# A change to a kernel

A Trainium2 kernel in raw Bass. Each change is traced through the code before it is run; then its result is given, and at the end why.

## The inputs

From the reference program:

~~~python
kernel_name = 'mk_seq_postln_d2_jaxref_r8_f668f7'
~~~

The reference program's inputs, by name, type and shape:

~~~text
L0_attn_inp: float32 [16, 256, 128]
L0_attn_W_in: float32 [128, 512]
L0_attn_conv_w: float32 [4, 1, 256]
L0_attn_conv_b: float32 [256]
L0_attn_W_x: float32 [256, 32]
L0_attn_W_dt: float32 [256, 256]
L0_attn_b_dt: float32 [256]
L0_attn_W_out: float32 [256, 128]
L0_attn_A: float32 [256, 16]
L0_attn_D: float32 [256]
L0_ffn_w_gate: float32 [352, 128]
L0_ffn_w_up: float32 [352, 128]
L0_ffn_w_down: float32 [128, 352]
L1_attn_Wq: float32 [128, 128]
L1_attn_Wk: float32 [128, 128]
L1_attn_Wv: float32 [128, 128]
L1_attn_Wo: float32 [128, 128]
L1_attn_lambda_q1: float32 [8]
L1_attn_lambda_k1: float32 [8]
L1_attn_lambda_q2: float32 [8]
L1_attn_lambda_k2: float32 [8]
L1_attn_ln_w: float32 [16]
L1_attn_ln_b: float32 [16]
L1_ffn_k0: bool [256, 512]
L1_ffn_k1: bool [512, 512]
L1_ffn_k2: bool [512, 128]
L1_ffn_s0: float32 []
L1_ffn_s1: float32 []
L1_ffn_s2: float32 []
~~~

## The kernel

This version passes the check below. Parts that the changes do not touch are left out, as marked.

~~~python
import math
from contextlib import ExitStack
import concourse.bass as bass
from concourse import mybir
ALU = mybir.AluOpType
ACT = mybir.ActivationFunctionType
AX = mybir.AxisListType
F32 = mybir.dt.float32
BF16 = mybir.dt.bfloat16
I32 = mybir.dt.int32
U8 = mybir.dt.uint8
P = 128
BATCH, SEQ, DM = 16, 256, 128
TILES = BATCH * SEQ // P
GT = 4
GTOK = GT * P
GROUPS = TILES // GT
DI, NS, TAPS = 256, 16, 4
CH = DI // P
LN_EPS = 1e-5
def layout(sizes):
    at, out = 0, {}
    for name, n in sizes:
        out[name] = (at, at + n)
        at += n
    return out, at
MAMBA_COLS, MAMBA_N = layout([
    ("w_in", 2 * DI), ("w_x", CH * 2 * NS), ("w_dt", CH * DI), ("w_out", CH * DM),
    ("conv_r", TAPS * DI), ("conv_b", CH), ("b_dt", CH), ("skip", CH), ("decay", CH * NS),
])
HID = 352
QB = 16
FFN_N = 2 * 3 * DM + HID
ATT_COLS, ATT_N = layout([
    ("wqkv", 3 * DM), ("wo", DM), ("cos", 2 * DM), ("sin", 2 * DM), ("lam", 32), ("lnwc", 1), ("lnbc", 1),
])
HEADS = 8
ATT_RING = 3
STACK, MAX_ROW = 72, 96
KB_N = (2 + 4) * 512 + 4 * DM
LAMBDA_INIT = 0.8 - 0.6 * math.exp(-0.3 * 12)
def wait(eng, sem, value):
    if not (isinstance(value, int) and value <= 0):
        eng.wait_ge(sem, value)
def min_group(a, b):
    return min(a, b) if isinstance(a, int) else a
class Ctx:
    pass
def layer_norm_stats(dve, nc, r, stats, mv, veps, chain, base):
    tiles = r.shape[1]
    for j in range(tiles):
        last = nc.vector.bn_stats(stats[:, j, :], r[:, j, :])
    last.then_inc(chain, 1)
    dve.wait_ge(chain, base + 1)
    nc.vector.tensor_copy(veps[:, 0:1], stats[:, 0, 0:1])
    for j in range(tiles):
        last = nc.vector.bn_aggr(mv[:, j, :], stats[:, j, :])
    last.then_inc(chain, 1)
    dve.wait_ge(chain, base + 2)
def normalize_tiles(nc, out, r, mv, rstd, done):
    for j in range(r.shape[1]):
        last = nc.vector.tensor_scalar(out[:, j, :], r[:, j, :], mv[:, j, 0:1], rstd[:, j:j + 1],
                                       ALU.subtract, ALU.mult)
# ... lines 64 to 73 stand in the diff
        def sb(name, shape, dt=F32):
            return ctx.enter_context(nc.sbuf_tensor("m_" + name, shape, dt))
        def ps(name, shape, dt=F32):
            return ctx.enter_context(nc.psum_tensor("m_" + name, shape, dt))
        def sem(name):
            return ctx.enter_context(nc.semaphore("m_" + name))
        def col(name):
            a, b = MAMBA_COLS[name]
            return k.mprm[:, a:b]
        w_in, w_x, w_dt, w_out = col("w_in"), col("w_x"), col("w_dt"), col("w_out")
        conv_r, conv_b, b_dt, skip, decay = (col(x) for x in ("conv_r", "conv_b", "b_dt", "skip", "decay"))
        ident = k.ident[:]
        center = sb("center", [P, P])
        wk = sb("wk", [P, TAPS, DI])
        wz = sb("wz", [P, DI])
        diag = sb("diag", [P, CH, P])
        xT = sb("xT", [P, 2, SEQ + 3])
        zraw = sb("zraw", [P, CH, GTOK])
        gate = sb("gate", [P, CH, GTOK])
        u = sb("u", [P, 2, CH, GTOK])
        bcs = sb("bcs", [2 * NS, GTOK])
        sp_a = sb("sp_a", [P, CH, GTOK])
        sp_r = sb("sp_r", [P, CH, GTOK])
        delta = sb("delta", [P, 2, CH, GTOK])
        du = sb("du", [P, 2, CH, GTOK])
        Bt = sb("Bt", [P, NS, GTOK])
        Ct = sb("Ct", [P, NS, GTOK])
        dBu = sb("dBu", [P, RD, GTOK])
        hS = sb("hS", [P, RS, GTOK])
        hC = sb("hC", [P, RH, GTOK])
        yg = sb("yg", [P, CH, GTOK])
        r = sb("r", [P, GT, P])
        stats = sb("stats", [P, GT, 6])
# ... lines 107 to 112 stand in the diff
        half_ready = sem("half_ready")
        zeros_ready = sem("zeros_ready")
        center_ready = sem("center_ready")
        diag_ready = sem("diag_ready")
        wcent_done = sem("wcent_done")
        wk_ready = sem("wk_ready")
        wz_ready = sem("wz_ready")
        x_turned = sem("x_turned")
        xT_ready = sem("xT_ready")
        conv_done = sem("conv_done")
        u_ready = sem("u_ready")
        z_done = sem("z_done")
        z_took = sem("z_took")
        gate_ready = sem("gate_ready")
        bc_done = sem("bc_done")
        bc_took = sem("bc_took")
        bc_out = sem("bc_out")
        b_in = [sem(f"b_in{q}") for q in range(NQ)]
        c_in = [sem(f"c_in{q}") for q in range(NQ)]
        dt_done = sem("dt_done")
        sp_step = sem("sp_step")
        delta_ready = sem("delta_ready")
        du_ready = sem("du_ready")
        decay_ready = sem("decay_ready")
        drive_ready = sem("drive_ready")
        scan_ready = sem("scan_ready")
        hcd_ready = sem("hcd_ready")
        hcp_ready = sem("hcp_ready")
        acc_done = sem("acc_done")
        y_step = sem("y_step")
        out_ready = sem("out_ready")
# ... lines 144 to 149 stand in the diff
        def on_dve(n, i):
            return UNITS * n + i - on_pool(n, i)
        def dram_rows(m, row):
            return k.bcd[m % 2, row:row + QS, :].unsqueeze(0).broadcast_to([P, QS, GTOK])
        block = ctx.enter_context(nc.Block())
        @block.sync
        def _(sp):
            for m in range(GROUPS):
                sp.wait_ge(bc_took, m + 1)
                sp.dma_start(k.bcd[m % 2], bcs[:]).then_inc(bc_out, 16)
                sp.wait_ge(bc_out, 16 * (m + 1))
                for q in range(NQ):
                    last = 2 * QS * (q + 1)
                    wait(sp, drive_ready, UNITS * (m - 1) + last)
                    sp.dma_start(Bt[:, QS * q:QS * q + QS, :], dram_rows(m, QS * q)).then_inc(b_in[q], 16)
                    if m:
                        wait(sp, hcd_ready, on_dve(m - 1, last))
                        wait(sp, hcp_ready, on_pool(m - 1, last))
                    sp.dma_start(Ct[:, QS * q:QS * q + QS, :], dram_rows(m, NS + QS * q)).then_inc(c_in[q], 16)
# ... lines 169 to 192 stand in the diff
                nc.vector.tensor_tensor(du[:, m % 2, c], delta[:, m % 2, c], u[:, m % 2, c],
                                        ALU.mult).then_inc(du_ready, 1)
            def leave(m):
                dve.wait_ge(acc_done, UNITS * (m + 1))
                dve.wait_ge(gate_ready, m + 1)
                for c in range(CH):
# ... lines 199 to 204 stand in the diff
                    in1=pp[1][:], op0=ALU.mult, op1=ALU.add).then_inc(r_ready, 1)
            def stat(m):
# ... lines 207 to 216 stand in the diff
                nc.vector.memset(a[:], 0.0).then_inc(zeros_ready, 1)
            dve.wait_ge(k.mprm_loaded, 16)
            dve.wait_ge(wz_ready, 1)
            for t in range(TAPS):
                nc.vector.tensor_tensor(wk[:, t], pp[1][:, 0:DI], conv_r[:, DI * t:DI * t + DI],
                                        ALU.mult).then_inc(wk_ready, 1)
            for c in range(CH):
                nc.vector.tensor_scalar(diag[:, c], ident, skip[:, c:c + 1], None, ALU.mult).then_inc(diag_ready, 1)
            for c in range(CH):
                drive_factor(0, c)
            dve.wait_ge(k.x_loaded, 16)
            for n in range(GROUPS + 1):
                for i in range(UNITS):
                    if n < GROUPS:
                        scan(n, i)
                        if i and not POOL_C[i - 1]:
                            times_c(n, i - 1)
                    if i == 1 and n >= 1:
                        leave(n - 1)
                    if i == 21 and n >= 1:
                        residual(n - 1)
                    if i == 23 and n >= 1:
                        stat(n - 1)
# ... lines 240 to 246 stand in the diff
        @block.scalar
        def _(act):
            def took_xT(m):
                act.wait_ge(x_turned, m + 1)
                nc.scalar.activation(xT[:, :, 1:SEQ + 1], pp[0][:].rearrange("p (a b) -> p a b", a=2),
                                     ACT.Copy).then_inc(xT_ready, 1)
            def took_z(m, c):
                act.wait_ge(z_done, CH * m + c + 1)
                nc.scalar.activation(zraw[:, c], pp[c][:], ACT.Copy).then_inc(z_took, 1)
            def silus(m):
                for c in range(CH):
                    act.wait_ge(conv_done, CH * m + c + 1)
                    wait(act, y_step, CH * (m - 1))
                    nc.scalar.activation(u[:, m % 2, c], pp[c][:], ACT.Silu,
                                         bias=conv_b[:, c:c + 1]).then_inc(u_ready, 1)
            def gates(m):
                act.wait_ge(z_took, CH * m + CH)
                wait(act, y_step, CH * m)
                nc.scalar.activation(gate[:].rearrange("p a b -> p (a b)"), zraw[:].rearrange("p a b -> p (a b)"),
                                     ACT.Silu).then_inc(gate_ready, 1)
            def took_bc(m):
                act.wait_ge(bc_done, m + 1)
                wait(act, bc_out, 16 * m)
                nc.scalar.activation(bcs[:], pp[0][0:2 * NS, :], ACT.Copy).then_inc(bc_took, 1)
            def softplus(m, c, step):
                src = pp[1 - c]
                if step == 0:
                    act.wait_ge(dt_done, CH * m + c + 1)
                    wait(act, delta_ready, CH * (m - 1) + c + 1)
                    nc.scalar.activation(sp_r[:, c], src[:], ACT.Relu, bias=b_dt[:, c:c + 1]).then_inc(sp_step, 1)
                elif step == 1:
                    nc.scalar.activation(sp_a[:, c], src[:], ACT.Abs, bias=b_dt[:, c:c + 1]).then_inc(sp_step, 1)
                else:
                    act.wait_ge(sp_step, 7 * m + 3 * c + 2)
                    nc.scalar.activation(sp_a[:, c], sp_a[:, c], ACT.Exp, scale=-1.0).then_inc(sp_step, 1)
            def log(m):
                act.wait_ge(sp_step, 7 * m + 6)
                nc.scalar.activation(sp_a[:].rearrange("p a b -> p (a b)"), sp_a[:].rearrange("p a b -> p (a b)"),
                                     ACT.Ln, bias=1.0).then_inc(sp_step, 1)
            def decays(n, i):
                s, c = divmod(i, CH)
# ... lines 288 to 297 stand in the diff
                if i == 14:
                    took_bc(m)
                if 16 <= i < 22:
                    softplus(m, (i - 16) // 3, (i - 16) % 3)
                if i == 23:
                    log(m)
                if i == 25:
                    took_z(m, 0)
                if i == 28:
                    took_z(m, 1)
                if i == 31 and m + 1 < GROUPS:
                    took_xT(m + 1)
            act.wait_ge(zeros_ready, 1)
            took_xT(0)
# ... lines 312 to 318 stand in the diff
                for i in range(UNITS):
                    decays(n, i)
                    if n + 1 < GROUPS:
# ... lines 322 to 327 stand in the diff
                pool.wait_ge(sp_step, 7 * m + 7)
                nc.gpsimd.tensor_tensor(delta[:, m % 2, c], sp_a[:, c], sp_r[:, c], ALU.add).then_inc(delta_ready, 1)
            def drive(n, i):
                s, c = divmod(i, CH)
                g = UNITS * n + i
                if s == 0:
                    pool.wait_ge(du_ready, CH * n + c + 1)
                if s % QS == 0 and c == 0:
                    pool.wait_ge(b_in[s // QS], 16 * (n + 1))
                wait(pool, scan_ready, g - RD + 1)
                nc.gpsimd.tensor_tensor(dBu[:, g % RD], du[:, n % 2, c], Bt[:, s], ALU.mult).then_inc(drive_ready, 1)
            def times_c(n, i):
                s = i // CH
                g = UNITS * n + i
# ... lines 342 to 348 stand in the diff
                sum_delta(0, c)
            pool.wait_ge(k.x_loaded, 16)
            for n in range(GROUPS + 1):
                for i in range(UNITS):
                    if n < GROUPS:
                        drive(n, i)
                    a, b = (n, i - LAG) if i >= LAG else (n - 1, UNITS + i - LAG)
                    if 0 <= a < GROUPS and POOL_C[b]:
                        times_c(a, b)
                    if i in (26, 27) and n + 1 < GROUPS:
                        sum_delta(n + 1, i - 26)
                    if i == 29 and n >= 1:
                        pool.wait_ge(stat_chain, 3 * (n - 1) + 3)
                        nc.gpsimd.tensor_tensor(rstd[:], veps[:], k.neg_half[:, 0:GT], ALU.pow).then_inc(rstd_ready, 1)
        @block.tensor
        def _(pe):
            def mm(out, lhsT, rhs, start=True, stop=True):
                return nc.tensor.matmul(out, lhsT, rhs, start=start, stop=stop)
            def turn_x(m):
                wait(pe, z_took, CH * (m - 1) + 1)
                for j in range(GT):
                    last = nc.tensor.transpose(pp[0][:, P * j:P * j + P], k.x_all[:, GT * m + j, :], ident)
                last.then_inc(x_turned, 1)
            def conv(m, c):
                pe.wait_ge(xT_ready, m + 1)
                wait(pe, z_took, CH * m)
                for t in range(TAPS):
                    last = mm(pp[c][:], wk[:, t, P * c:P * c + P], xT[:, :, t:t + SEQ], t == 0, t == TAPS - 1)
                last.then_inc(conv_done, 1)
            def z_proj(m, c):
                if c == 0:
                    pe.wait_ge(sp_step, 7 * m + 5)
                else:
                    pe.wait_ge(sp_step, 7 * m + 2)
                    wait(pe, r_ready, m - 1)
                mm(pp[c][:], wz[:, P * c:P * c + P], xT[:, :, 1:SEQ + 1]).then_inc(z_done, 1)
            def bc_proj(m):
                pe.wait_ge(u_ready, CH * m + CH)
                for c in range(CH):
                    last = mm(pp[0][0:2 * NS, :], w_x[:, 2 * NS * c:2 * NS * c + 2 * NS], u[:, m % 2, c],
                              c == 0, c == CH - 1)
                last.then_inc(bc_done, 1)
            def dt_proj(m, mc):
                if mc:
                    pe.wait_ge(bc_took, m + 1)
                for c in range(CH):
                    last = mm(pp[1 - mc][:], w_dt[:, DI * c + P * mc:DI * c + P * mc + P], u[:, m % 2, c],
                              c == 0, c == CH - 1)
                last.then_inc(dt_done, 1)
            def accumulate(n, i):
                s, c = divmod(i, CH)
                g = UNITS * n + i
                if POOL_C[i]:
                    pe.wait_ge(hcp_ready, on_pool(n, i + 1))
                else:
                    pe.wait_ge(hcd_ready, on_dve(n, i + 1))
                if s == 0:
                    wait(pe, y_step, CH * (n - 1) + c + 1)
                if i in (SKIP_AT, SKIP_AT + 1):
                    mm(yac[c][:], diag[:, c], u[:, n % 2, c], False, False)
                mm(yac[c][:], ident, hC[:, g % RH], s == 0, s == NS - 1).then_inc(acc_done, 1)
            def project_out(m):
                pe.wait_ge(y_step, CH * m + CH)
                pe.wait_ge(sp_step, 7 * min(m + 2, GROUPS - 1) + 2)
                for j in range(GT):
                    for c in range(CH):
                        last = mm(pp[1][:, P * j:P * j + P], yg[:, c, P * j:P * j + P],
                                  w_out[:, P * c:P * c + P], c == 0, c == CH - 1)
                last.then_inc(out_ready, 1)
            def step(m, i):
                if i == 0:
                    conv(m, 0)
                if i == 2:
                    conv(m, 1)
                if i == 8:
                    bc_proj(m)
                if i == 10:
                    dt_proj(m, 0)
                if i == 12:
                    dt_proj(m, 1)
# ... lines 429 to 432 left out
                if i == 26 and m + 1 < GROUPS:
# ... lines 434 to 442 left out
            for i in range(UNITS):
# ... lines 444 to 447 left out
            for n in range(GROUPS + 1):
                for i in range(UNITS):
                    if n < GROUPS:
                        accumulate(n, i)
                    if n + 1 < GROUPS:
# ... lines 453 to 455 left out
def ffn_phase(nc, k):
# ... lines 457 to 461 left out
    with ctx:
        def sb(name, shape, dt=F32):
            return ctx.enter_context(nc.sbuf_tensor("f_" + name, shape, dt))
        def ps(name, shape, dt=F32):
            return ctx.enter_context(nc.psum_tensor("f_" + name, shape, dt))
        def sem(name):
            return ctx.enter_context(nc.semaphore("f_" + name))
        class Quant:
            def __init__(self, name, nb):
                self.nb = nb
                self.scale = sb(name + "_scale", [P, nb])
# ... lines 473 to 489 left out
        mv = sb("mv", [P, GT, 2])
        veps = sb("veps", [P, GT])
        rstd = sb("rstd", [P, GT])
# ... lines 493 to 510 left out
        norm_chain = sem("norm_chain")
        def blocks(eng, body, first=-1):
            for n in range(first, 2):
                body(n)
            with eng.Fori(2, GROUPS - 1) as n:
                body(n)
            for n in range(GROUPS - 1, GROUPS + 2):
                body(n)
        def has(n, lag):
            return not isinstance(n, int) or 0 <= n + lag < GROUPS
        def quant_front(dve, q, src, m):
# ... lines 522 to 525 left out
            nc.vector.tensor_reduce(q.scale[:], src, AX.X, ALU.max, apply_absolute_value=True).then_inc(q.front, 1)
            dve.wait_ge(q.front, b + 1)
            nc.vector.tensor_scalar(q.scale[:], q.scale[:], 1.0 / 6.0, 1e-12, ALU.mult, ALU.max).then_inc(q.front, 1)
            dve.wait_ge(q.front, b + 2)
            nc.vector.reciprocal(q.inv[:], q.scale[:]).then_inc(q.front, 1)
            dve.wait_ge(q.front, b + 3)
            nc.vector.tensor_scalar(q.inv[:], q.inv[:], 1.0 - 2.0 ** -22, None, ALU.mult).then_inc(q.front, 1)
            dve.wait_ge(q.front, b + 4)
            nc.vector.tensor_tensor(q.xs[:], src, q.inv[:].unsqueeze(2).broadcast_to([P, q.nb, QB]),
                                    ALU.mult).then_inc(q.front, 1)
# ... lines 536 to 539 left out
            nc.vector.tensor_scalar(q.magic[:], q.magic[:], 1.0, 1.5 * 2.0 ** 22, ALU.max, ALU.mult).then_inc(q.front, 1)
        def quant_middle(pool, q, m):
            pool.wait_ge(q.front, 7 * m + 7)
            nc.gpsimd.tensor_tensor(q.q[:], q.xs[:], q.magic[:], ALU.add).then_inc(q.middle, 1)
            pool.wait_ge(q.middle, 2 * m + 1)
            nc.gpsimd.tensor_tensor(q.q[:], q.q[:], q.magic[:], ALU.subtract).then_inc(q.middle, 1)
        def quant_back(dve, q, m):
            dve.wait_ge(q.middle, 2 * m + 2)
            nc.vector.tensor_tensor(q.out[:], q.q[:], q.scale[:].unsqueeze(2).broadcast_to([P, q.nb, QB]),
                                    ALU.mult).then_inc(q.back, 1)
# ... lines 550 to 568 left out
        def _(dve):
            def x_blocks(m):
                return k.x_all[:, bass.ds(GT * m, GT), :].rearrange("p a (b e) -> p (a b) e", e=QB)
# ... lines 572 to 576 left out
            def hidden(n, j):
                if has(n, 0):
                    dve.wait_ge(silu_ready, GT * n + j + 1)
                    nc.vector.tensor_tensor(hid[:, j], sg[:, j], up[j % 2][:, 0:HID], ALU.mult).then_inc(hid_ready, 1)
            def body(n):
# ... lines 582 to 588 left out
                if has(n, -2):
                    m = n - 2
                    dve.wait_ge(rstd_ready, m + 1)
                    normalize_tiles(nc, k.x_all[:, bass.ds(GT * m, GT), :], r, mv, rstd, norm_chain)
# ... lines 593 to 600 left out
                if has(n, -1):
                    m = n - 1
                    wait(dve, norm_chain, m)
                    dve.wait_ge(down_ready, GT * m + GT)
                    nc.vector.tensor_tensor(r[:], k.x_all[:, bass.ds(GT * m, GT), :], dn[:], ALU.add).then_inc(r_ready, 1)
                    dve.wait_ge(r_ready, m + 1)
                    layer_norm_stats(dve, nc, r, stats, mv, veps, stat_chain, 3 * m)
                    nc.vector.tensor_scalar(veps[:], mv[:, :, 1], LN_EPS, None, ALU.add).then_inc(stat_chain, 1)
            blocks(dve, body, 0)
            dve.wait_ge(norm_chain, GROUPS)
        @block.gpsimd
        def _(pool):
            quant_middle(pool, qx, 0)
            quant_middle(pool, qw, 0)
            def body(n):
# ... lines 616 to 619 left out
                if has(n, -1):
                    pool.wait_ge(stat_chain, 3 * (n - 1) + 3)
                    nc.gpsimd.tensor_tensor(rstd[:], veps[:], k.neg_half[:, 0:GT], ALU.pow).then_inc(rstd_ready, 1)
            blocks(pool, body, 0)
        @block.scalar
        def _(act):
            for n, dst in enumerate((wgT, wuT)):
                act.wait_ge(w_turned, n + 1)
                nc.scalar.activation(dst[:], (gp[0], up[0])[n][:, 0:HID], ACT.Copy).then_inc(w_copied, 1)
            act.wait_ge(w_turned, 3)
            for c, (_, rows) in enumerate(HC):
                last = nc.scalar.activation(wdT[0:rows, c, :], tx[0:rows, P * c:P * c + P], ACT.Copy)
            last.then_inc(w_copied, 1)
            def body(n):
# ... lines 634 to 638 left out
                if has(n, -1):
                    for j in range(GT):
# ... lines 641 to 644 left out
                        nc.scalar.activation(hqT[:, j % 2, 0:full], src[:, 0:full], ACT.Copy)
                        rows = HC[-1][1]
                        nc.scalar.activation(hqT[0:rows, j % 2, full], src[0:rows, full], ACT.Copy).then_inc(h_copied, 1)
                if has(n, 1):
                    act.wait_ge(x_turned, n + 2)
                    wait(act, up_ready, GT * (n + 1))
                    nc.scalar.activation(xqT[:], tx[:], ACT.Copy).then_inc(x_copied, 1)
            blocks(act, body)
        @block.tensor
        def _(pe):
# ... lines 655 to 657 left out
            for n, dst in enumerate((gp[0], up[0])):
                for c, (at, rows) in enumerate(HC):
                    a = (len(HC) * n + c) * DM
                    last = nc.tensor.transpose(dst[:, at:at + rows], wq[0:rows, a:a + DM], ident[0:rows, 0:rows])
                last.then_inc(w_turned, 1)
            for c, (at, rows) in enumerate(HC):
                a = 2 * len(HC) * DM + at
# ... lines 665 to 667 left out
            def body(n):
# ... lines 669 to 676 left out
                if has(n, -1):
# ... lines 678 to 681 left out
                    def turn(j):
                        wait(pe, h_copied, GT * m + j - 1)
                        for at, rows in HC:
                            last = nc.tensor.transpose(th[j % 2][0:rows, at:at + P], hq[:, j, at:at + rows], ident)
# ... lines 686 to 705 left out
def attention_phase(nc, k):
    NH, HD, MAPS, VW = HEADS, 8, 2 * HEADS, 16
    TS = SEQ // P
# ... lines 709 to 716 left out
    with ctx:
        def sb(name, shape, dt=F32):
            return ctx.enter_context(nc.sbuf_tensor("a_" + name, shape, dt))
        def ps(name, shape, dt=F32):
            return ctx.enter_context(nc.psum_tensor("a_" + name, shape, dt))
        def sem(name):
            return ctx.enter_context(nc.semaphore("a_" + name))
# ... lines 724 to 763 left out
        mv = sb("mv", [P, TS, 2])
        veps = sb("veps", [P, TS])
        rstd = sb("rstd", [P, TS])
# ... lines 767 to 809 left out
        norm_chain = sem("norm_chain")
# ... lines 811 to 844 left out
        def _(dve):
# ... lines 846 to 849 left out
            nc.vector.tensor_tensor(lam4[:], lam[:, 0:4:2, :], lam[:, 1:4:2, :], ALU.mult).then_inc(lam_chain, 1)
            dve.wait_ge(lam_chain, 1)
            nc.vector.tensor_reduce(lam2[:], lam4[:], AX.X, ALU.add).then_inc(lam_chain, 1)
            nc.vector.tensor_scalar(wo_w[:], wo, col("lnwc"), 1.0 - LAM0, ALU.mult, ALU.mult).then_inc(const_ready, 1)
            dve.wait_ge(const_ready, 2)
            nc.vector.tensor_scalar(lnb[:], lnb[:], col("lnbc"), None, ALU.mult).then_inc(const_ready, 1)
            dve.wait_ge(lam_chain, 3)
            nc.vector.scalar_tensor_tensor(out=neg_lam[:], in0=lam2[:, 0:1], scalar=-1.0, in1=lam2[:, 1:2],
                                           op0=ALU.mult, op1=ALU.add).then_inc(lam_chain, 1)
            dve.wait_ge(lam_chain, 4)
            nc.vector.tensor_scalar(neg_lam[:], neg_lam[:], -LAM0, None, ALU.add).then_inc(lam_chain, 1)
            dve.wait_ge(lam_chain, 5)
            dve.wait_ge(const_ready, 4)
            def row_max(n, i):
                m = n + 1
                q, pair = divmod(i, MAPS // 2)
# ... lines 866 to 884 left out
            def leave(m, g):
# ... lines 886 to 889 left out
                nc.vector.tensor_tensor(av[:, :, g].rearrange("p q e (j v) -> p q (e j) v", v=VW),
                                        src[:, :, 0:VW].rearrange("p (q a) v -> p q a v", q=TS),
                                        rec[:, g].rearrange("p (q a) -> p q a", q=TS).unsqueeze(3).broadcast_to(
                                            [P, TS, GM, VW]), ALU.mult).then_inc(left, 1)
            def difference(m):
# ... lines 895 to 897 left out
                nc.vector.scalar_tensor_tensor(out=o[:].rearrange("p (a j) v -> p a (j v)", j=GH), in0=pairs[:, :, 1],
                                               scalar=neg_lam[:, 0:1], in1=pairs[:, :, 0],
                                               op0=ALU.mult, op1=ALU.add).then_inc(o_ready, 1)
            def mean_square(m):
                dve.wait_ge(osq_ready, m + 1)
                wait(dve, rms_chain, 2 * m)
                nc.vector.tensor_reduce(ms[:], osq[:], AX.X, ALU.add).then_inc(ms_ready, 1)
            def head_norm(m):
                dve.wait_ge(rms_chain, 2 * m + 2)
                wait(dve, o_turned, m)
                nc.vector.tensor_tensor(on[:].rearrange("p q (h v) -> p (q h) v", v=VW), o[:],
                                        rms[:].unsqueeze(2).broadcast_to([P, TS * NH, VW]), ALU.mult).then_inc(on_ready, 1)
            def residual(m):
                wait(dve, norm_chain, m)
                dve.wait_ge(out_done, m + 1)
                nc.vector.tensor_tensor(r[:], k.x_all[:, bass.ds(TS * m, TS), :],
                                        ma[:, 0:SEQ].rearrange("p (a b) -> p a b", a=TS), ALU.add).then_inc(r_ready, 1)
                dve.wait_ge(r_ready, m + 1)
                layer_norm_stats(dve, nc, r, stats, mv, veps, stat_chain, 3 * m)
                nc.vector.tensor_scalar(veps[:], mv[:, :, 1], LN_EPS, None, ALU.add).then_inc(stat_chain, 1)
            def normalize(m):
                dve.wait_ge(rstd_ready, m + 1)
                normalize_tiles(nc, k.x_all[:, bass.ds(TS * m, TS), :], r, mv, rstd, norm_chain)
            def body(n, slot):
                for i in range(MAPS):
# ... lines 923 to 926 left out
                    if i == 8 and has(n, -3):
                        normalize(n - 3)
# ... lines 929 to 940 left out
            dve.wait_ge(norm_chain, BATCH)
        @block.gpsimd
        def _(pool):
# ... lines 944 to 947 left out
            def copy_x(m):
                nc.gpsimd.tensor_copy(xin[:], k.x_all[:, bass.ds(TS * m, TS), :]).then_inc(x_ready, 1)
            def rotate(m, s):
# ... lines 951 to 953 left out
                for t in range(TS):
                    last = nc.gpsimd.tensor_tensor(rc[:, t].rearrange("p (a c) -> p a c", a=2),
                                                   qk[:, t].rearrange("p (a c) -> p a c", a=2),
                                                   cos[:, t].unsqueeze(1).broadcast_to([P, 2, P]), ALU.mult)
                last.then_inc(rope, 1)
                for h in range(2):
                    for t in range(TS):
# ... lines 961 to 963 left out
                        for z in range(2):
                            last = nc.gpsimd.tensor_tensor(dst[:, 4 * z:4 * z + 4], src[:, 4 * z:4 * z + 4], fac, ALU.mult)
# ... lines 966 to 968 left out
                nc.gpsimd.tensor_tensor(rot[:], rc[:], rs[:], ALU.add).then_inc(rope, 1)
# ... lines 970 to 985 left out
            def body(n, slot):
                if has(n, -3):
                    pool.wait_ge(stat_chain, 3 * (n - 3) + 3)
                    nc.gpsimd.tensor_tensor(rstd[:], veps[:], k.neg_half[:, 0:TS], ALU.pow).then_inc(rstd_ready, 1)
# ... lines 990 to 1000 left out
                if has(n, -1):
                    m = n - 1
                    pool.wait_ge(ms_ready, m + 1)
                    nc.gpsimd.tensor_tensor(ms_eps[:], ms[:], eps[:], ALU.add).then_inc(rms_chain, 1)
# ... lines 1005 to 1009 left out
        def _(act):
            act.wait_ge(lam_chain, 2)
            nc.scalar.activation(lam2[:], lam2[:], ACT.Exp).then_inc(lam_chain, 1)
            def copy_sums(m, g):
                act.wait_ge(pv_done, HG * m + g + 1)
                wait(act, pv_turned, HG * (m - 1) + g + 1)
                nc.scalar.activation(pvT[:, g], pv[g][:].rearrange("p e t -> p (e t)"), ACT.Copy).then_inc(pv_copied, 1)
            def body(n, slot):
                for u in range(MAPS):
                    if has(n, 0):
# ... lines 1020 to 1023 left out
                        nc.scalar.activation(pT[:, u // 2, u % 2], s2[u % 2][:], ACT.Exp, scale=float(HD) ** -0.25).then_inc(exp_ready, 1)
                    if u == 2 and has(n, -1):
                        copy_sums(n - 1, 1)
                    if u == 3 and has(n, 2):
# ... lines 1028 to 1031 left out
                        nc.scalar.activation(qkT[:], mb[:], ACT.Copy).then_inc(split_a, 1)
                        nc.scalar.activation(part[:, 0].rearrange("p a t -> p (a t)"), mb[:], ACT.Copy).then_inc(split_a, 1)
                    if u == 5 and has(n, 2):
                        act.wait_ge(split_p, 2 * (n + 2) + 1)
                        nc.scalar.activation(part[:, 1].rearrange("p a t -> p (a t)"), res[:], ACT.Copy).then_inc(split_a, 1)
                    if u == 5 and has(n, 3):
                        act.wait_ge(x_turned, n + 4)
                        wait(act, qkv_done, 2 * (n + 3))
                        nc.scalar.activation(xT[:], ma[:, 0:SEQ], ACT.Copy).then_inc(xT_ready, 1)
                    if u == 7 and has(n, 3):
                        m = n + 3
                        for t in range(TS):
                            act.wait_ge(qkv_done, 2 * m + t + 1)
                            wait(act, v_ready, m - 2)
                            nc.scalar.activation(qkv[:, slot, t], (mb, ma)[t][:, 0:3 * P], ACT.Copy).then_inc(qkv_ready, 1)
                    if u == 9 and has(n, -2):
                        act.wait_ge(o_turned, n - 1)
                        wait(act, out_done, n - 2)
                        nc.scalar.activation(oT[:], mb[:, 0:SEQ], ACT.Copy).then_inc(oT_ready, 1)
                    if u == 10 and has(n, 0):
                        copy_sums(n, 0)
                    if u == 13 and has(n, 1):
# ... lines 1054 to 1056 left out
                        nc.scalar.activation(nmT[:], ma[:].bitcast(BF16)[0:3 * MAPS, 0:SEQ], ACT.Copy).then_inc(nmT_ready, 1)
                    if u == 14 and has(n, -1):
# ... lines 1059 to 1061 left out
                        nc.scalar.activation(osq[:], o[:], ACT.Square, scale=VW ** -0.5).then_inc(osq_ready, 1)
            blocks(act, body)
        @block.tensor
        def _(pe):
# ... lines 1066 to 1078 left out
            def maxima(n, slot, i):
                m = n + 1
                s = (slot + 1) % RING
                q, pair = divmod(i, MAPS // 2)
# ... lines 1083 to 1097 left out
            def turn_sums(m, g):
                pe.wait_ge(pv_copied, HG * m + g + 1)
                dst = pv[g][:].rearrange("p e t -> p (e t)")
                for q in range(TS):
                    for e in range(2):
                        at = SEQ * q + P * e
                        last = nc.tensor.transpose(dst[:, at:at + P], pvT[:, g, SEQ * e + P * q:SEQ * e + P * q + P], ident)
                last.then_inc(pv_turned, 1)
            def body(n, slot):
                for u in range(MAPS):
# ... lines 1108 to 1118 left out
                    if u == 2 and has(n, 2):
# ... lines 1120 to 1122 left out
                        for a in range(2):
                            for t in range(TS):
                                at = SEQ * a + P * t
                                last = nc.tensor.transpose(mb[:, at:at + P], rot[:, t, P * a:P * a + P], ident)
# ... lines 1127 to 1171 left out
def mlp_phase(nc, k, out):
# ... lines 1173 to 1175 left out
    with ctx:
        def sb(name, shape, dt=F32):
            return ctx.enter_context(nc.sbuf_tensor("b_" + name, shape, dt))
        def ps(name, shape, dt=F32):
            return ctx.enter_context(nc.psum_tensor("b_" + name, shape, dt))
        def sem(name):
            return ctx.enter_context(nc.semaphore("b_" + name))
# ... lines 1183 to 1200 left out
        mv = sb("mv", [P, GT, 2])
        veps = sb("veps", [P, GT])
        rstd = sb("rstd", [P, GT])
# ... lines 1204 to 1216 left out
        norm_chain = sem("norm_chain")
# ... lines 1218 to 1220 left out
        def blocks(eng, body):
            for n in range(-2, 2):
                body(n, n % 2)
            with eng.Fori(0, (GROUPS - 4) // 2) as i:
                body(2 * i + 2, 0)
                body(2 * i + 3, 1)
            for n in range(GROUPS - 2, GROUPS + 2):
                body(n, n % 2)
        def has(n, lag):
            return not isinstance(n, int) or 0 <= n + lag < GROUPS
# ... lines 1231 to 1244 left out
        def _(sp):
            dst = out.rearrange("b (j p) d -> p (b j) d", p=P)
            def body(n, p):
                if has(n, -2):
                    m = n - 2
                    sp.wait_ge(norm_chain, m + 1)
                    sp.dma_start(dst[:, bass.ds(GT * m, GT), :], k.x_all[:, bass.ds(GT * m, GT), :]).then_inc(stored, 16)
            blocks(sp, body)
            sp.wait_ge(stored, 16 * GROUPS)
        @block.vector
        def _(dve):
            dve.wait_ge(k.kbits_loaded, 32)
            nc.vector.tensor_scalar(w01[:, 0:F], kb[:, F:2 * F], 2.0, -1.0, ALU.mult, ALU.add).then_inc(w_ready, 1)
            nc.vector.tensor_scalar(w0b[:], kb[:, 0:F], 2.0, -1.0, ALU.mult, ALU.add).then_inc(w_ready, 1)
            nc.vector.tensor_scalar(scl2[:], scl[:, 0:2], 2.0, None, ALU.mult).then_inc(w_ready, 1)
# ... lines 1260 to 1266 left out
            def body(n, p):
                if has(n, 2):
                    wait(dve, x_turned, n + 2)
                    nc.vector.tensor_scalar(xin[:], k.x_all[:, bass.ds(GT * (n + 2), GT), :], 1.0, None,
                                            ALU.mult).then_inc(x_ready, 1)
                if isinstance(n, int) and n == -2:
                    nc.vector.tensor_scalar(w01[:, F:], kb[:, 2 * F:], 2.0, -1.0, ALU.mult, ALU.add).then_inc(w_ready, 1)
                for i in range(len(TILES_OF_BLOCK)):
# ... lines 1275 to 1278 left out
                    if tile and tile[0] is H2:
                        _, m, _, c, at = tile
                        dve.wait_ge(h2_done, at + 1)
                        wait(dve, H2.rest_ready, at - H2.ring + 1)
                        nc.vector.tensor_scalar(full_tile(H2, c), hp[c][:], scl2[:, 1:2], 0.0, ALU.mult,
                                                ALU.max).then_inc(H2.full_ready, 1)
                    if i == 6 and has(n, -2):
                        m = n - 2
                        dve.wait_ge(rstd_ready, m + 1)
                        normalize_tiles(nc, k.x_all[:, bass.ds(GT * m, GT), :], r, mv, rstd, norm_chain)
                    if i == 0 and has(n, -2):
                        m = n - 2
                        wait(dve, norm_chain, m)
                        dve.wait_ge(out_done, m + 1)
                        nc.vector.scalar_tensor_tensor(
                            out=r[:].rearrange("p a b -> p (a b)"), in0=op[:].rearrange("p a b -> p (a b)"),
                            scalar=scl[:, 2:3], in1=k.x_all[:, bass.ds(GT * m, GT), :].rearrange("p a b -> p (a b)"),
                            op0=ALU.mult, op1=ALU.add).then_inc(r_ready, 1)
                    if i == 3 and has(n, -2):
                        m = n - 2
                        dve.wait_ge(r_ready, m + 1)
                        layer_norm_stats(dve, nc, r, stats, mv, veps, stat_chain, 3 * m)
                        nc.vector.tensor_scalar(veps[:], mv[:, :, 1], LN_EPS, None, ALU.add).then_inc(stat_chain, 1)
            blocks(dve, body)
        @block.gpsimd
        def _(pool):
            def body(n, p):
                for i in range(len(TILES_OF_BLOCK)):
                    if i == 4 and has(n, -2):
                        pool.wait_ge(stat_chain, 3 * (n - 2) + 3)
                        nc.gpsimd.tensor_tensor(rstd[:], veps[:], k.neg_half[:, 0:GT], ALU.pow).then_inc(rstd_ready, 1)
                    tile = late(n, p, i, 0)
                    if tile:
                        s, m, q, c, at = tile
                        pool.wait_ge(s.high_ready, at + 1)
                        wait(pool, s.low_ready, at - s.ring + 1)
# ... lines 1315 to 1318 left out
        def _(act):
            act.wait_ge(w_ready, 3)
            def high(tile):
                s, m, p, c, at = tile
                if s is H1:
                    act.wait_ge(h1_done, at + 1)
                    wait(act, H1.rest_ready, at - H1.ring + 1)
                    nc.scalar.activation(full_tile(H1, c), gp[c % 2][:], ACT.Relu,
                                         scale=scl2[:, 0:1]).then_inc(H1.full_ready, 1)
                    wait(act, h2_done, FC * (m - 1))
                elif s is X:
                    act.wait_ge(x_turned, m + 1)
                    wait(act, X.rest_ready, m)
                    nc.scalar.activation(full_tile(X, c), tp[:], ACT.Copy).then_inc(X.full_ready, 1)
# ... lines 1333 to 1335 left out
                act.wait_ge(s.full_ready, at + 1)
                nc.scalar.activation(part_tile(s, p, c, 0), full_tile(s, c), ACT.Copy).then_inc(s.high_ready, 1)
            def middle(tile):
                s, m, p, c, at = tile
                act.wait_ge(s.rest_ready, at + 1)
                nc.scalar.activation(part_tile(s, p, c, 1), rest_tile(s, c), ACT.Copy).then_inc(s.middle_ready, 1)
# ... lines 1342 to 1405 left out
def build(nc, io, out):
    ctx = ExitStack()
    with ctx:
        k = Ctx()
        def sb(name, shape, dt=F32):
            return ctx.enter_context(nc.sbuf_tensor(name, shape, dt))
        k.x_all = sb("x_all", [P, TILES, DM])
# ... lines 1413 to 1416 left out
        k.bcd = nc.dram_tensor("bcd", [2, 2 * NS, GTOK], F32, kind="Internal").ap()
# ... lines 1418 to 1423 left out
        with nc.Block() as block:
            @block.sync
            def _(sp):
                x = io["x"].rearrange("b (j p) d -> p (b j) d", p=P)
                sp.dma_start(k.x_all[:, 0:GT], x[:, 0:GT]).then_inc(k.x0_loaded, 16)
                sp.dma_start(k.ident[:], io["ident"]).then_inc(k.ident_loaded, 16)
                sp.dma_start(k.mprm[:], io["mprm"]).then_inc(k.mprm_loaded, 16)
                sp.dma_start(k.x_all[:, GT:], x[:, GT:]).then_inc(k.x_loaded, 16)
# ... lines 1432 to 1442 left out
def kernel(**inputs):
# ... lines 1444 to 1458 left out
    mblocks = {
# ... lines 1460 to 1467 left out
        "decay": chunks(i[m + "A"]),
# ... lines 1469 to 1514 left out
~~~

## The check

Each version is built for the chip and then run in the instruction-level simulator with its race detector on. The run must end, and the outputs must be finite and agree with the reference within bounds. A version can fail by a data race, a semaphore race, a deadlock, NaN or inf, wrong values, a read of memory that it has not written, or a refusal by the build. The simulator fills memory that was never written with NaN and refuses most reads of bytes that still belong to an earlier tile.

## Change 1, to the kernel above

~~~diff
--- before.py
+++ after.py
@@ -64,10 +64,10 @@
     last.then_inc(done, 1)
 def mamba_phase(nc, k):
     UNITS = CH * NS
-    RA, RD, RH, RS = 4, 8, 8, 8
+    RA, RD, RH, RS = 4, 8, 8, 4
     LAG = 4
     NQ, QS = 4, NS // 4
-    POOL_C = [c == 1 and s % 3 != 1 for s in range(NS) for c in range(CH)]
+    POOL_C = [c == 1 and s * 9 % 16 < 9 for s in range(NS) for c in range(CH)]
     SKIP_AT = 14
     ctx = ExitStack()
     with ctx:
@@ -107,6 +107,8 @@
         mv = sb("mv", [P, GT, 2])
         veps = sb("veps", [P, GT])
         rstd = sb("rstd", [P, GT])
+        shift = sb("shift", [P, GT])
+        zero = sb("zero", [P, 2, 1])
         dA = [ps(f"dA{i}", [P, 2, SEQ]) for i in range(RA)]
         yac = [ps(f"yac{c}", [P, GTOK]) for c in range(CH)]
         pp = [ps(f"pp{i}", [P, GTOK]) for i in range(2)]
@@ -144,6 +146,7 @@
         r_ready = sem("r_ready")
         stat_chain = sem("stat_chain")
         rstd_ready = sem("rstd_ready")
+        shift_ready = sem("shift_ready")
         norm_chain = sem("norm_chain")
         def on_pool(n, i):
             return n * sum(POOL_C) + sum(POOL_C[:i])
@@ -169,24 +172,25 @@
         @block.vector
         def _(dve):
             def scan(n, i):
-                s, c = divmod(i, CH)
                 g = UNITS * n + i
                 dve.wait_ge(decay_ready, g + 1)
                 dve.wait_ge(drive_ready, g + 1)
-                at = (n, i - RS + 1) if i >= RS else (n - 1, UNITS + i - RS + 1)
-                if at[0] >= 0:
-                    wait(dve, hcp_ready, on_pool(*at))
-                    wait(dve, hcd_ready, on_dve(*at))
-                nc.vector.tensor_tensor_scan(hS[:, g % RS], dA[g % RA][:].rearrange("p a b -> p (a b)"), dBu[:, g % RD],
-                                             0.0, ALU.mult, ALU.add).then_inc(scan_ready, 1)
+                decay = dA[g % RA][:].rearrange("p a b -> p (a b)")
+                if POOL_C[i]:
+                    at = on_pool(n, i)
+                    wait(dve, hcp_ready, at - RS + 1)
+                    out = hS[:, at % RS]
+                else:
+                    out = decay
+                nc.vector.tensor_tensor_scan(out, decay, dBu[:, g % RD], 0.0, ALU.mult, ALU.add).then_inc(scan_ready, 1)
             def times_c(n, i):
-                s, c = divmod(i, CH)
+                s = i // CH
                 g = UNITS * n + i
                 dve.wait_ge(scan_ready, g + 1)
                 if s % QS == 0:
                     dve.wait_ge(c_in[s // QS], 16 * (n + 1))
                 wait(dve, acc_done, g - RH + 1)
-                nc.vector.tensor_tensor(hC[:, g % RH], hS[:, g % RS], Ct[:, s],
+                nc.vector.tensor_tensor(hC[:, g % RH], dA[g % RA][:].rearrange("p a b -> p (a b)"), Ct[:, s],
                                         ALU.mult).then_inc(hcd_ready, 1)
             def drive_factor(m, c):
                 dve.wait_ge(delta_ready, CH * m + c + 1)
@@ -199,6 +203,7 @@
                     nc.vector.tensor_tensor(yg[:, c], yac[c][:], gate[:, c], ALU.mult).then_inc(y_step, 1)
             def residual(m):
                 dve.wait_ge(out_ready, m + 1)
+                wait(dve, norm_chain, m)
                 nc.vector.scalar_tensor_tensor(
                     out=r[:].rearrange("p a b -> p (a b)"),
                     in0=k.x_all[:, GT * m:GT * m + GT, :].rearrange("p a b -> p (a b)"), scalar=2.0,
@@ -207,10 +212,13 @@
                 dve.wait_ge(r_ready, m + 1)
                 layer_norm_stats(dve, nc, r, stats, mv, veps, stat_chain, 3 * m)
                 nc.vector.tensor_scalar(veps[:], mv[:, :, 1], LN_EPS, None, ALU.add).then_inc(stat_chain, 1)
-            def normalize(m):
+            def shifts(m):
                 dve.wait_ge(rstd_ready, m + 1)
-                normalize_tiles(nc, k.x_all[:, GT * m:GT * m + GT, :], r, mv, rstd, norm_chain)
+                wait(dve, norm_chain, m)
+                nc.vector.scalar_tensor_tensor(out=shift[:], in0=mv[:, :, 0], scalar=-1.0, in1=rstd[:],
+                                               op0=ALU.mult, op1=ALU.mult).then_inc(shift_ready, 1)
             nc.vector.memset(xT[:], 0.0).then_inc(zeros_ready, 1)
+            nc.vector.memset(zero[:], 0.0).then_inc(zeros_ready, 1)
             dve.wait_ge(k.ident_loaded, 16)
             nc.vector.tensor_scalar(center[:], ident, -1.0 / DM, None, ALU.add).then_inc(center_ready, 1)
             for a in dA:
@@ -240,7 +248,7 @@
                     if i in (27, 28) and n + 1 < GROUPS:
                         drive_factor(n + 1, i - 27)
                     if i == 30 and n >= 1:
-                        normalize(n - 1)
+                        shifts(n - 1)
                 if n < GROUPS and not POOL_C[UNITS - 1]:
                     times_c(n, UNITS - 1)
             dve.wait_ge(norm_chain, GROUPS)
@@ -288,10 +296,21 @@
                 g = UNITS * n + i
                 if s == 0:
                     act.wait_ge(delta_ready, CH * n + c + 1)
-                wait(act, scan_ready, g - RA + 1)
+                before = (n, i - RA) if i >= RA else (n - 1, UNITS + i - RA)
+                if before[0] >= 0 and not POOL_C[before[1]]:
+                    act.wait_ge(hcd_ready, on_dve(before[0], before[1] + 1))
+                    nc.scalar.activation(dA[g % RA][:, :, 0:1], zero[:], ACT.Copy)
+                else:
+                    wait(act, scan_ready, g - RA + 1)
                 nc.scalar.activation(dA[g % RA][:, :, 1:SEQ],
                                      delta[:, n % 2, c].rearrange("p (a b) -> p a b", a=2)[:, :, 1:SEQ],
                                      ACT.Exp, scale=decay[:, NS * c + s:NS * c + s + 1]).then_inc(decay_ready, 1)
+            def normalize(m):
+                act.wait_ge(shift_ready, m + 1)
+                for j in range(GT):
+                    last = nc.scalar.activation(k.x_all[:, GT * m + j, :], r[:, j, :], ACT.Identity,
+                                                scale=rstd[:, j:j + 1], bias=shift[:, j:j + 1])
+                last.then_inc(norm_chain, 1)
             def step(m, i):
                 if i == 10:
                     silus(m)
@@ -312,7 +331,7 @@
             act.wait_ge(k.mprm_loaded, 16)
             act.wait_ge(wcent_done, 1)
             nc.scalar.activation(wz[:], pp[1][:, DI:2 * DI], ACT.Copy).then_inc(wz_ready, 1)
-            act.wait_ge(zeros_ready, 1 + RA)
+            act.wait_ge(zeros_ready, 2 + RA)
             for i in range(UNITS):
                 step(0, i)
             for n in range(GROUPS):
@@ -322,6 +341,10 @@
                         step(n + 1, i)
                     if i == 10:
                         gates(n)
+                    if i == 4 and n >= 2:
+                        normalize(n - 2)
+            normalize(GROUPS - 2)
+            normalize(GROUPS - 1)
         @block.gpsimd
         def _(pool):
             def sum_delta(m, c):
@@ -342,7 +365,8 @@
                 pool.wait_ge(scan_ready, g + 1)
                 pool.wait_ge(c_in[s // QS], 16 * (n + 1))
                 wait(pool, acc_done, g - RH + 1)
-                nc.gpsimd.tensor_tensor(hC[:, g % RH], hS[:, g % RS], Ct[:, s], ALU.mult).then_inc(hcp_ready, 1)
+                nc.gpsimd.tensor_tensor(hC[:, g % RH], hS[:, on_pool(n, i) % RS], Ct[:, s],
+                                        ALU.mult).then_inc(hcp_ready, 1)
             nc.gpsimd.memset(k.neg_half[:], -0.5).then_inc(half_ready, 1)
             pool.wait_ge(half_ready, 1)
             for c in range(CH):
~~~

### Trace

1. The diff, in order.
 - Constants: RS goes 8 to 4 (hS shrinks), and POOL_C becomes `c == 1 and s * 9 % 16 < 9`.
 - New SBUF tiles `shift` [P,4] and `zero` [P,2,1]; new semaphore `shift_ready`.
 - `scan`: Pool units write `hS[:, at % RS]`; the others write in place into PSUM `dA[g % RA]`. The waits on hcd_ready go, and the hcp_ready wait is renumbered.
 - DVE `times_c` reads dA instead of hS.
 - `residual` gains a wait on norm_chain m.
 - DVE `normalize` becomes `shifts`; a memset of `zero` adds one zeros_ready increment.
 - `decays`: zeroes column 0 of dA after a DVE unit, waiting on hcd_ready; otherwise waits scan_ready as before.
 - `normalize` moves to ACT, with calls at i == 4 and after the loop; the zeros_ready wait becomes 2 + RA.
 - Pool `times_c` reads hS by Pool index.

2. POOL_C by hand. s*9%16 for s = 0..15 is 0, 9, 2, 11, 4, 13, 6, 15, 8, 1, 10, 3, 12, 5, 14, 7. Below 9: s = 0, 2, 4, 6, 8, 9, 11, 13, 15. Pool units are i = 1, 5, 9, 13, 17, 19, 23, 27, 31, nine per group; 23 stay on DVE. Unit 31 remains on Pool, so the tail `if n < GROUPS and not POOL_C[UNITS - 1]` stays idle. on_pool and on_dve derive from the list, so the Ct reload waits and PE's `accumulate` waits follow it.

3. hS ring. Is a slot reused before Pool has read it? `at = on_pool(n, i)` writes slot at % 4; its previous user is Pool index at-4. `wait(dve, hcp_ready, at - RS + 1)` asks for at-3, which includes index at-4. Pool reads `hS[:, on_pool(n, i) % RS]`, the same slot, after `scan_ready, g + 1`. Example: n=0, i=19 has at=5, slot 1, waits hcp_ready 2, so units 1 and 5 are consumed; index 1 was unit 5. Correct. Across groups: n=1, i=1 has at=9, slot 1, waits 6, covering index 5 (unit 19). Correct.

4. Can that wait block forever? Four Pool indices back is at least 14 units back. Pool does unit g-14 in its step g-10, after `drive` g-10, which needs only scans through g-18. DVE is already at g. It closes.

5. In-place scan and the reset. Column 0 of each 256-token half must be 0 in dA so that the state restarts; the scan replaces it with h. Slot 1 sees units 1P, 5P, 9P, 13P, 17P, 21D, 25D, 29D; slot 3 sees 3D, 7D, 11D, 15D, then 19P, 23P, 27P, 31P; slots 0 and 2 are all D.
 `before` is the unit four earlier. Unit 25 has before 21, D: zeroed. Unit 1 of n=1 has before (0, 29), D: zeroed. Unit 5 has before 1, P: its scan only read dA, so column 0 still holds 0. For n=0, i<4, before[0] = -1, and the DVE memset supplies the zero. Every case is covered.

6. Does ACT overwrite dA while DVE still reads it? After a D unit, `act.wait_ge(hcd_ready, on_dve(before[0], before[1] + 1))` counts the product of that unit itself, and that product waited for its scan through `dve.wait_ge(scan_ready, g + 1)`. Example: n=0, unit 4, before 0: on_dve(0,1) = 1. Unit 7, before 3: on_dve(0,4) = 4-1 = 3, units 0, 2, 3. Right. After a P unit, scan_ready g-3 includes the scan of g-4, dA's only reader.
 The zeroing carries no increment; the Exp after it does. The Trainium skill's PSUM page says the ScalarE queue is strict FIFO and that engine-attached updates fire on completion, so the decay_ready increment comes behind the zeroing. The two writes touch disjoint columns, 0 and 1:SEQ. Each dA is 512 fp32, one bank, so ACT and DVE meet in no bank at once.

7. Operand legality. The scan takes dA from PSUM and dBu from SBUF; `times_c` takes dA and Ct. The Trainium skill allows a VectorE instruction at most one tensor input from PSUM; both keep to it. Output is fp32 into PSUM, 4 bytes. Input and output of the scan coincide element for element, so no later input is overwritten. The zeroing takes [P,2,1] SBUF to [P,2,1] PSUM. `zero` is written by the second memset; ACT waits `zeros_ready, 2 + RA` = 6, and the increments are xT, zero and four dA, six. `took_xT(0)` needs only the first, by the same FIFO queue.

8. Does ACT waiting on the product, rather than the scan, close a cycle? decays(g) needs DVE product g-4, issued right after scan(g-3), whose decay is already issued. That product waits `acc_done, g - RH + 1` with g-4 for g: PE through unit g-12. As far as that wait goes, PE may wait, at its step p, for ACT events up to step p+12. Printed waits: dt_proj(m,1) at PE 12 needs bc_took at ACT 14; bc_proj at 8 needs silus at 10. z_proj is after 12 on PE as far as the left-out `step` lines allow, and needs ACT 20 (sp_step 7m+5). All within 12.
 DVE `leave` at i = 1 blocks for unit 31 of the last group, done by Pool in step 3; Pool drives 0..3 need only old scans, du_ready from DVE i = 27 and 28 of the loop before, and b_in[0], whose DMA waits for no DVE work after `leave`. Product (n,0) is issued before `leave`, so decays(n,4) proceeds. Ct: product (n,0) needs c_in[0], whose DMA needs units 0..7 of group n-1 and, ahead of it on the sync queue, bc_took n+1 from ACT step 14 of loop n-1 and the bcd store's bc_out. No cycle appears.

9. Residual and project_out. DVE residual(n-1) at i = 21 waits on PE, which waits sp_step of ACT step 17; decays(17) needs product 13, Pool, hence scan 13. Product 20 is issued before residual. Unit 21 was a DVE unit before and still is. `stat`, `shifts` and Pool's pow at 29 follow: shifts at 30 waits rstd_ready, and Pool reaches step 29 through drive(29), which needs scan 22. Closed.

10. Layer norm across engines. normalize(m) runs at ACT loop m+2, i=4, for m = 0..5, then 6 and 7 after the loop. It waits shift_ready m+1, set by DVE loop m+1, i=30, which needs decays only of loop m+1. `residual(m)` in loop m+1 waits norm_chain m, meaning normalize(m-1), issued at ACT loop m+1, i=4. For m=7, loop 8 waits 7; ACT issues normalize(6) after its loop, needing shifts(6) of loop 7. Then normalize(7) needs shifts(7) of loop 8. norm_chain rises once per group, and `dve.wait_ge(norm_chain, GROUPS)` reads 8.

11. Is rstd overwritten while ACT still scales with it? Pool's pow has no norm_chain wait. It waits stat_chain 3(n-1)+3, and that stat follows residual(n-1), which waited norm_chain n-1, so normalize(n-2) has finished. r is covered by the same wait; `shift` by the wait in `shifts`. veps: Pool's read precedes rstd_ready, which DVE awaits before the next stat. mv is read only by DVE and Pool-free. x_all group m: PE's transposes reached ACT through x_turned, and DVE's residual read precedes shift_ready.

12. Values: shift = -mean*rstd, and Identity(rstd*r + shift) is (r - mean)*rstd. Scale and bias are [P,1] fp32, a form that ScalarE takes. hS frees 8 KiB per partition; the new tiles are tiny. The local name `decay` in `scan` does not affect the one in `decays`.

13. No fault found. The riskiest new access is ACT's rewriting of a dA slot that DVE scanned in place; `act.wait_ge(hcd_ready, on_dve(before[0], before[1] + 1))` closes it, and the zeroing restores the reset. The remaining doubt lies in left-out PE step placements. The forecast is a pass.

Verdict before the run: it passes the check (chance of passing: 88 in 100).

### Result

The version passed the check. It also gave the right result on a Trainium2 chip.

## Why change 1 passed

A near version read memory that it had not written, or went out of bounds:

~~~text
RuntimeError: Attempt to read data for sbuf tensor m_hS (id: 27) accessed memory that's uninitialized
~~~

From that version to this one:

~~~diff
--- before.py
+++ after.py
@@ -366,5 +366,6 @@
                 pool.wait_ge(c_in[s // QS], 16 * (n + 1))
                 wait(pool, acc_done, g - RH + 1)
-                nc.gpsimd.tensor_tensor(hC[:, g % RH], hS[:, s % RS], Ct[:, s], ALU.mult).then_inc(hcp_ready, 1)
+                nc.gpsimd.tensor_tensor(hC[:, g % RH], hS[:, on_pool(n, i) % RS], Ct[:, s],
+                                        ALU.mult).then_inc(hcp_ready, 1)
             nc.gpsimd.memset(k.neg_half[:], -0.5).then_inc(half_ready, 1)
             pool.wait_ge(half_ready, 1)
~~~

The place most easily broken is the renumbered `hS` ring. Only Pool units still write it, at `hS[:, at % RS]`, where `at = on_pool(n, i)` counts Pool units. The reader must use the same number: `hS[:, on_pool(n, i) % RS]`. `wait(dve, hcp_ready, at - RS + 1)` then holds back a slot's reuse.

The near version read `hS[:, s % RS]`. Its first Pool unit, i = 1 (s = 0), agrees by chance: slot 0 on both sides. The second, i = 5 (s = 2), is Pool index 1, written to slot 1 but read from slot 2. Slot 2's first writer is index 2, unit 9. Pool issues that product in its step 9, just after `drive` 9, on which scan 9 waits, so slot 2 is most likely still unwritten. The message names `m_hS` as uninitialized but not the unit; every other Pool unit reads a slot that its own or an earlier scan has written, so only unit 5 can meet unwritten memory.

The rule, that writer and reader of a ring must index it by the same count, comes from the code.

The in-place scan in `dA` holds because ACT waits `on_dve(before[0], before[1] + 1)` and rewrites column 0 with `zero`.

The trace in hindsight. The forecast was right. Step 3 decided it by matching the slot of writer and reader, which is exactly where the near version failed; steps 5 and 6 closed the in-place `dA`.

Step 9 is false at "drive(29), which needs scan 22": `scan_ready, g - RD + 1` gives 22, met by units 0 to 21, so scan 21 suffices. The conclusion stands, since DVE has issued scan 30 by then.

Step 6 infers ScalarE completion order from strict FIFO, which the Trainium skill states without spelling out completion. Step 8 rests partly on left-out step placements. The passes in the simulator and on the chip show no deadlock there in those runs.

To carry over. When a ring changes from serving every unit to serving a subset, check that the write slot, the read slot and the reuse wait all count that subset; test the second member, because the first can agree by chance.
